# A change to a kernel

A Trainium2 kernel in Tile for eight cores. Each change is traced through the code before it is run; then its result is given, and at the end why.

## The inputs

From the reference program:

~~~python
kernel_name = 'mk_xattn_ffn_d1_seqx_r8_136057'
~~~

The reference program's inputs, by name, type and shape, before any split over the cores:

~~~text
x: bfloat16 [16, 128, 256]
ctx_1024: bfloat16 [16, 128, 128]
fside_BxSx2_0: bfloat16 [16, 128, 2]
L0_xattn_Wq: bfloat16 [256, 256]
L0_xattn_Wkv: bfloat16 [128, 512]
L0_xattn_Wout: bfloat16 [256, 256]
L0_xattn_bout: bfloat16 [256]
L0_ffn_W1: bfloat16 [1024, 256]
L0_ffn_b1: bfloat16 [1024]
L0_ffn_W2: bfloat16 [256, 1024]
L0_ffn_b2: bfloat16 [256]
L0_ffn_s_act1: bfloat16 [1]
L0_ffn_s_act2: bfloat16 [1]
~~~

## The kernel

This version passes the check below.

~~~python
import math
import concourse.bass as bass
from concourse import mybir
F32 = mybir.dt.float32
BF16 = mybir.dt.bfloat16
I32 = mybir.dt.int32
ALU = mybir.AluOpType
ACTF = mybir.ActivationFunctionType
AX = mybir.AxisListType
MAGIC = 1.5 * 2.0**23
NB = 2
CORES = ("core_a", "core_b", "hbm")
GROUPS = [list(range(8))]
SCALE = 1.0 / math.sqrt(8.0)
DEN_LO, DEN_HI = 1e-15, 1e15
def input_shard_spec():
    return {
        "x": (CORES, None, None),
        "ctx_1024": (CORES, None, None),
        "fside_BxSx2_0": (CORES, None, None),
        "L0_ffn_W1": (CORES, None),
        "L0_ffn_W2": (None, CORES),
    }
def kernel(tc, ins, outs):
    nc = tc.nc
    x, ctx, pos = ins["x"], ins["ctx_1024"], ins["fside_BxSx2_0"]
    Wq, Wkv, Wout, bout = (ins["L0_xattn_" + k] for k in ("Wq", "Wkv", "Wout", "bout"))
    W1, b1, W2, b2 = (ins["L0_ffn_" + k] for k in ("W1", "b1", "W2", "b2"))
    s1, s2 = ins["L0_ffn_s_act1"], ins["L0_ffn_s_act2"]
    out = outs[0]
    v, act, pool, pe = nc.vector, nc.scalar, nc.gpsimd, nc.tensor
    with (
        tc.tile_pool(name="sb", bufs=1) as sb,
        tc.tile_pool(name="work", bufs=2) as wk,
        tc.tile_pool(name="psl", bufs=2, space=bass.MemoryType.PSUM) as psl,
        tc.tile_pool(name="psm", bufs=2, space=bass.MemoryType.PSUM) as psm,
        tc.tile_pool(name="pso", bufs=1, space=bass.MemoryType.PSUM) as pso,
    ):
        def T(shape, dt, name):
            return sb.tile(shape, dt, name=name)
        def mm_ps(shape, dt, name):
            return psm.tile(shape, dt, name=name, tag="mm")
        x_sb = T([128, NB, 256], BF16, "x_sb")
        ctx_sb = T([128, NB, 128], BF16, "ctx_sb")
        pos_sb = T([128, NB, 2], BF16, "pos_sb")
        wq_sb = T([128, 2, 256], BF16, "wq_sb")
        wkv_sb = T([128, 512], BF16, "wkv_sb")
        wo_sb = T([128, 2, 256], BF16, "wo_sb")
        w12 = T([128, 2, 256], BF16, "w12")
        b1_sb = T([8, 128], BF16, "b1_sb")
        b2_sb = T([128, 256], BF16, "b2_sb")
        bo_sb = T([1, 256], BF16, "bo_sb")
        ss = T([128, 2], BF16, "ss")
        ident = T([128, 128], BF16, "ident")
        m16 = T([128, 4, 4], BF16, "m16")
        m4 = T([128, 4], BF16, "m4")
        mask = T([128, 4, 128], BF16, "mask")
        neg192 = T([128, 256], BF16, "neg192")
        neg128 = T([128, 128], BF16, "neg128")
        ones_row = T([2, 128], BF16, "ones_row")
        c128 = T([128, 1], F32, "c128")
        c192 = T([128, 1], F32, "c192")
        magic = T([128, 2], F32, "magic")
        mhalf = T([128, 1], F32, "mhalf")
        s24 = T([24, 3, 8], BF16, "s24")
        s8 = T([24, 8], BF16, "s8")
        sel = T([24, 8, 128], BF16, "sel")
        vaug = T([128, NB, 32, 9], BF16, "vaug")
        avt = pso.tile([128, 512], F32, name="avt")
        xb = pso.tile([128, 512], F32, name="xb")
        av = avt[:, 0:288].rearrange("p (h e) -> p h e", e=9)
        def constants():
            v.memset(neg192[:], -192.0)
            v.memset(neg128[:], -128.0)
            pool.memset(ident[:], 1.0)
            pool.affine_select(out=ident[:], in_=ident[:], pattern=[[-1, 128]], base=0,
                               channel_multiplier=1, compare_op=ALU.is_equal, fill=0.0)
            v.memset(m16[:], 1.0)
            pool.affine_select(out=m16[:], in_=m16[:], pattern=[[-32, 4], [-8, 4]], base=0,
                               channel_multiplier=1, compare_op=ALU.is_ge, fill=0.0)
            pool.affine_select(out=m16[:], in_=m16[:], pattern=[[32, 4], [8, 4]], base=7,
                               channel_multiplier=-1, compare_op=ALU.is_ge, fill=0.0)
            v.memset(ones_row[:], 1.0)
            v.memset(c128[:], 128.0)
            v.memset(c192[:], 192.0)
            v.memset(magic[:, 0:1], MAGIC)
            v.memset(magic[:, 1:2], -MAGIC)
            v.memset(mhalf[:], -0.5)
            v.memset(vaug[:, :, :, 8:9], 1.0)
            v.memset(s24[:], 1.0)
            pool.affine_select(out=s24[:], in_=s24[:], pattern=[[-8, 3], [-1, 8]], base=0,
                               channel_multiplier=1, compare_op=ALU.is_equal, fill=0.0)
            v.tensor_reduce(out=m4[:], in_=m16[:].rearrange("p g j -> p j g"), axis=AX.X, op=ALU.max)
            pool.tensor_copy(mask[:], m4[:].unsqueeze(2).to_broadcast([128, 4, 128]))
            v.tensor_reduce(out=s8[:], in_=s24[:].rearrange("p i t -> p t i"), axis=AX.X, op=ALU.max)
            v.tensor_copy(sel[:], s8[:].unsqueeze(2).to_broadcast([24, 8, 128]))
        def warm(n, cols=224):
            for _ in range(n):
                pe.matmul(avt[:, 288:288 + cols], lhsT=neg128[:], rhs=neg192[:, 0:cols], start=True, stop=True)
        ang = T([128, NB, 2, 2, 2, 2], F32, "ang")
        angk = T([128, NB, 2, 8], F32, "angk")
        sck = T([128, NB, 2, 16, 8], BF16, "sck")
        scq = T([128, NB, 2, 16, 8], BF16, "scq")
        def angles():
            pos_bc = pos_sb[:].unsqueeze(3).to_broadcast([128, NB, 2, 2])
            for c in range(2):
                for f in range(2):
                    v.tensor_scalar(out=ang[:, :, c, :, f], in0=pos_bc, scalar1=(1.0, 0.01)[f] / (2 * math.pi),
                                    scalar2=(0.25, 0.0)[c], op0=ALU.mult, op1=ALU.add)
            angv = ang[:].rearrange("n b c p f s -> n b c (p f s)")
            v.tensor_scalar(out=angk[:], in0=angv, scalar1=MAGIC, scalar2=-MAGIC, op0=ALU.add, op1=ALU.add)
            v.tensor_tensor(out=angk[:], in0=angv, in1=angk[:], op=ALU.subtract)
            for b in range(NB):
                act.activation(sck[:, b], angk[:, b].unsqueeze(2).to_broadcast([128, 2, 16, 8]), ACTF.Sin, scale=2 * math.pi)
        def scale_tables(eng, b):
            eng.tensor_scalar(out=scq[:, b], in0=sck[:, b], scalar1=rstd[:, b:b + 1], scalar2=None, op0=ALU.mult)
        xn = T([128, NB, 256], BF16, "xn")
        mv = T([128, NB, 2], F32, "mv")
        rstd = T([128, NB], F32, "rstd")
        sts = T([128, NB, 6], F32, "sts")
        def ln1_aggr(b):
            v.bn_aggr(mv[:, b], sts[:, b])
        def ln1_rstd(b):
            v.tensor_scalar(out=rstd[:, b:b + 1], in0=mv[:, b, 1:2], scalar1=1e-5, scalar2=None, op0=ALU.add)
            pool.tensor_tensor(out=rstd[:, b:b + 1], in0=rstd[:, b:b + 1], in1=mhalf[:], op=ALU.pow)
        def ln1(b):
            ln1_aggr(b)
            ln1_rstd(b)
        def center(eng, b):
            eng.tensor_scalar(out=xn[:, b], in0=x_sb[:, b], scalar1=mv[:, b, 0:1], scalar2=None, op0=ALU.subtract)
        tabs = T([128, NB, 2, 2, 128], BF16, "tabs")
        xT = T([128, NB, 2, 128], BF16, "xT")
        cT = T([128, NB, 128], BF16, "cT")
        kblk = T([128, NB, 2, 4, 128], BF16, "kblk")
        qprod = T([128, NB, 2, 2, 128], BF16, "qprod")
        kprod = T([128, NB, 2, 2, 128], BF16, "kprod")
        kr = T([128, NB, 2, 128], BF16, "kr")
        wks = T([128, 256], BF16, "wks")
        wqs = T([128, 512], BF16, "wqs")
        wq_flat = wq_sb[:].rearrange("p k m -> p (k m)")
        def swap(eng, dst, src, s):
            d = dst.rearrange("p (m s) -> p m s", s=2)[:, :, s:s + 1]
            o = src.rearrange("p (m s) -> p m s", s=2)[:, :, 1 - s:2 - s]
            if s == 0:
                eng.tensor_scalar(out=d, in0=o, scalar1=-1.0, scalar2=None, op0=ALU.mult)
            else:
                eng.tensor_copy(d, o)
        def tables(b, which):
            tps = mm_ps([128, len(which), 2, 128], BF16, f"tabps{b}{which[0]}")
            for n, i in enumerate(which):
                for c in range(2):
                    pe.transpose(tps[:, n, c], (scq, sck)[i][:, b, c].rearrange("n r d -> n (r d)"), ident[:])
            return tps
        def k_tables():
            tps = mm_ps([128, NB, 2, 128], BF16, "ktabps")
            for b in range(NB):
                for c in range(2):
                    pe.transpose(tps[:, b, c], sck[:, b, c].rearrange("n r d -> n (r d)"), ident[:])
            return tps
        def x_transpose(b):
            xtp = mm_ps([128, 2, 128], BF16, f"xtp{b}")
            for k in range(2):
                pe.transpose(xtp[:, k], xn[:, b, k * 128:(k + 1) * 128], ident[:])
            return xtp
        def k_proj(ps, b, t):
            for s in range(2):
                pe.matmul(ps[:, s], lhsT=(wkv_sb, wks)[s][:, t * 128:(t + 1) * 128], rhs=cT[:, b], start=True, stop=True)
        def q_proj(ps, b, t):
            for s in range(2):
                for k in range(2):
                    w = wq_flat if s == 0 else wqs[:]
                    pe.matmul(ps[:, s], lhsT=w[:, k * 256 + t * 128:k * 256 + (t + 1) * 128], rhs=xT[:, b, k],
                              start=(k == 0), stop=(k == 1))
        def rot(dst, ps, b, i, t):
            v.tensor_tensor(out=dst[:, b, t], in0=ps, in1=tabs[:, b, i], op=ALU.mult)
        def rot2(dst, ps, b, i):
            v.tensor_tensor(out=dst[:, b], in0=ps, in1=tabs[:, b, i].unsqueeze(1).to_broadcast([128, 2, 2, 128]), op=ALU.mult)
        qr = T([128, NB, 2, 128], BF16, "qr")
        def q_add(b, t0, t1):
            v.tensor_tensor(out=qr[:, b, t0:t1], in0=qprod[:, b, t0:t1, 0], in1=qprod[:, b, t0:t1, 1], op=ALU.add)
        def k_add(b, t0, t1):
            v.tensor_tensor(out=kr[:, b, t0:t1], in0=kprod[:, b, t0:t1, 0], in1=kprod[:, b, t0:t1, 1], op=ALU.add)
        def k_mask(eng, b, t0, t1):
            n = t1 - t0
            eng.tensor_tensor(out=kblk[:, b, t0:t1], in0=kr[:, b, t0:t1].unsqueeze(2).to_broadcast([128, n, 4, 128]),
                              in1=mask[:].unsqueeze(1).to_broadcast([128, n, 4, 128]), op=ALU.mult)
        def v_proj(b):
            vps = mm_ps([128, 256], F32, f"vps{b}")
            pe.matmul(vps[:], lhsT=cT[:, b], rhs=wkv_sb[:, 256:512], start=True, stop=True)
            return vps
        def v_copy(eng, b, vps):
            (eng.tensor_copy if eng is v else eng.copy)(vaug[:, b, :, 0:8], vps[:].rearrange("n (h e) -> n h e", e=8))
        mx = T([128, 2], BF16, "mx")
        mxall = T([128, 8, 2], BF16, "mxall")
        wpay = T([128, 512], BF16, "wpay")
        w1a = T([128, 8, 256], BF16, "w1a")
        w2a = T([128, 8, 256], BF16, "w2a")
        sf = T([128, 2], F32, "sf")
        rsf = T([128, 2], F32, "rsf")
        s1sq = T([128, 2], F32, "s1sq")
        sw = T([128, 2], F32, "sw")
        inv = T([128, 2], F32, "inv")
        sc = T([128, 2], F32, "sc")
        isc = T([128, 2], F32, "isc")
        cc = T([128, 1], F32, "cc")
        b2f = T([128, 256], F32, "b2f")
        b1i = T([128, 8], F32, "b1i")
        b1p = T([128, 3, 8], BF16, "b1p")
        b1T = T([24, 128], BF16, "b1T")
        def bcast(dst, src, stream):
            with tc.collective(replica_groups=GROUPS, shared_outs=[dst], sems=1, stream=stream) as c:
                (recv,) = c.sems
                c.remote_dma_broadcast_einops(dst, src, remote_sem=recv, repeat="R p f -> S p R f")
                c.wait_inc(recv, 16, acquire=[dst])
        def absmax():
            v.tensor_reduce(out=mx[:], in_=w12[:], axis=AX.X, op=ALU.max, apply_absolute_value=True)
            bcast(mxall[:], mx[:], "mx")
        def scales_pre():
            pool.tensor_copy(sf[:], ss[:])
            pool.tensor_tensor(out=s1sq[:, 0:1], in0=sf[:, 0:1], in1=sf[:, 0:1], op=ALU.mult)
            pool.tensor_scalar(out=s1sq[:, 1:2], in0=s1sq[:, 0:1], scalar1=1e-5, scalar2=None, op0=ALU.mult)
        def scales_pre2():
            v.reciprocal(rsf[:], sf[:])
        wi = T([128, 2, 256], BF16, "wi")
        mx2 = T([128, 2], BF16, "mx2")
        m1 = T([2, 1], F32, "m1")
        md = T([2, 2], BF16, "md")
        def scale_a():
            v.tensor_reduce(out=mx2[:], in_=mxall[:].rearrange("p r w -> p w r"), axis=AX.X, op=ALU.max)
            mt = mm_ps([2, 128], BF16, "mt")
            pe.transpose(mt[:], mx2[:], ident[:])
            return mt
        def scale_b(mt):
            v.tensor_reduce(out=m1[:], in_=mt[:], axis=AX.X, op=ALU.max)
            v.tensor_scalar(out=md[:], in0=ident[0:2, 0:2], scalar1=m1[:], scalar2=None, op0=ALU.mult)
            mbc = mm_ps([128, 2], F32, "mbc")
            pe.matmul(mbc[:], lhsT=ones_row[:], rhs=md[:], start=True, stop=True)
            return mbc
        def scale_c(mbc):
            v.tensor_scalar(out=sw[:], in0=mbc[:], scalar1=1.0 / 7.0, scalar2=None, op0=ALU.mult)
            v.reciprocal(inv[:], sw[:])
        def quant():
            for i in range(2):
                v.tensor_scalar(out=wi[:, i], in0=w12[:, i], scalar1=inv[:, i:i + 1], scalar2=192.0, op0=ALU.mult, op1=ALU.add)
        def w_transpose():
            wps = mm_ps([128, 4, 128], BF16, "wps")
            for i in range(2):
                for k in range(2):
                    pe.transpose(wps[:, 2 * i + k], wi[:, i, k * 128:(k + 1) * 128], ident[:])
            return wps
        def send_w(wps, between):
            v.tensor_scalar(out=wpay[:], in0=wps[:].rearrange("p i f -> p (i f)"), scalar1=-192.0, scalar2=None, op0=ALU.add)
            with tc.collective(replica_groups=GROUPS, shared_outs=[w1a[:], w2a[:]], sems=2, stream="w") as c:
                r1, r2 = c.sems
                c.remote_dma_broadcast_einops(w1a[:], wpay[:, 0:256], remote_sem=r1, repeat="R p f -> S p R f")
                c.remote_dma_broadcast_einops(w2a[:], wpay[:, 256:512], remote_sem=r2, repeat="R p f -> S p R f")
                between()
                c.wait_inc(r1, 16, acquire=[w1a[:]])
                c.wait_inc(r2, 16, acquire=[w2a[:]])
        def scales_post():
            v.tensor_tensor(out=sc[:], in0=sf[:], in1=sw[:], op=ALU.mult)
            v.tensor_tensor(out=cc[:], in0=sc[:, 0:1], in1=rsf[:, 1:2], op=ALU.mult)
            v.reciprocal(isc[:], sc[:])
        def b1_transpose():
            b1t = mm_ps([128, 8], BF16, "b1t")
            pe.transpose(b1t[:], b1_sb[:], ident[0:8, 0:8])
            v.tensor_copy(b1i[:], b1t[:])
        def b1_steps(eng):
            def int1():
                eng.tensor_scalar(out=b1i[:], in0=b1i[:], scalar1=isc[:, 0:1], scalar2=2.0**31, op0=ALU.mult, op1=ALU.min)
            def int2():
                eng.tensor_scalar(out=b1i[:], in0=b1i[:], scalar1=-(2.0**31), scalar2=MAGIC, op0=ALU.max, op1=ALU.add)
            def int3():
                eng.tensor_scalar(out=b1i[:], in0=b1i[:], scalar1=-MAGIC, scalar2=None, op0=ALU.add)
            def part(i):
                return lambda: eng.tensor_copy(b1p[:, i], b1i[:])
            def rest(i):
                return lambda: eng.tensor_tensor(out=b1i[:], in0=b1i[:], in1=b1p[:, i], op=ALU.subtract)
            return [int1, int2, int3, part(0), rest(0), part(1), rest(1), part(2)]
        def b1_rows():
            ps = mm_ps([24, 128], BF16, "b1Tp")
            pe.transpose(ps[:], b1p[:].rearrange("p i t -> p (i t)"), ident[:])
            v.tensor_copy(b1T[:], ps[:])
        def b2_int():
            act.activation(b2f[:], b2_sb[:], ACTF.Identity, scale=isc[:, 1:2], bias=magic[:, 0:1])
            act.activation(b2f[:], b2f[:], ACTF.Identity, bias=magic[:, 1:2])
        def b2_clip():
            v.tensor_scalar(out=b2f[:], in0=b2f[:], scalar1=2.0**31, scalar2=-(2.0**31), op0=ALU.min, op1=ALU.max)
        every = [T([128, 8, 258], BF16, f"every{b}") for b in range(NB)]
        at = T([128, NB, 32, 8], BF16, "at")
        rden = T([128, NB, 32], F32, "rden")
        atT = T([128, NB, 2, 128], BF16, "atT")
        wTs = [T([128, 8, 128], BF16, f"wT{i}") for i in range(4)]
        def norm_r(b, lo, hi):
            v.reciprocal(rden[:, b, lo:hi], av[:, lo:hi, 8])
        def norm_m(b, lo, hi):
            v.tensor_tensor(out=at[:, b, lo:hi], in0=av[:, lo:hi, 0:8],
                            in1=rden[:, b, lo:hi].unsqueeze(2).to_broadcast([128, hi - lo, 8]), op=ALU.mult)
        def norm(b, lo, hi):
            norm_r(b, lo, hi)
            norm_m(b, lo, hi)
        def at_transpose(b, t):
            ps = mm_ps([128, 128], BF16, "atT_ps")
            pe.transpose(ps[:], at[:, b, 16 * t:16 * t + 16].rearrange("p h e -> p (h e)"), ident[:])
            return ps
        def at_copy(b, t, ps):
            v.tensor_copy(atT[:, b, t], ps[:])
        split_q = {(0, 0), (0, 1)}
        def logits(b, gg):
            lg = psl.tile([128, 2, 4, 128], F32, name="lg", tag="lg")
            for j in range(4):
                for g2 in range(2):
                    g = gg * 2 + g2
                    t, r = g // 4, g % 4
                    terms = [qprod[32 * r:32 * r + 32, b, t, s] for s in range(2)] if (b, t) in split_q else [qr[32 * r:32 * r + 32, b, t]]
                    for n, rhs in enumerate(terms):
                        pe.matmul(lg[:, g2, j], lhsT=kblk[32 * r:32 * r + 32, b, t, j], rhs=rhs,
                                  start=(n == 0), stop=(n == len(terms) - 1))
            return lg
        def expw(b, gg, lg):
            act.activation(wTs[gg][:], lg[:].rearrange("p a j q -> p (a j) q"), ACTF.Exp, scale=SCALE)
        def av_mm(b, gg):
            for h8 in range(8):
                h = gg * 8 + h8
                pe.matmul(av[:, h], lhsT=wTs[gg][:, h8], rhs=vaug[:, b, h], start=True, stop=True)
        def attn_safe(b):
            for g in range(8):
                t, r = g // 4, g % 4
                lg = psl.tile([128, 4, 128], F32, name="lgs", tag="lg")
                terms = [qprod[32 * r:32 * r + 32, b, t, s] for s in range(2)] if (b, t) in split_q else [qr[32 * r:32 * r + 32, b, t]]
                for n, lhsT in enumerate(terms):
                    pe.matmul(lg[:], lhsT=lhsT, rhs=kblk[32 * r:32 * r + 32, b, t], start=(n == 0), stop=(n == len(terms) - 1))
                mrow = wk.tile([128, 4], F32, name="mrow")
                v.tensor_reduce(out=mrow[:], in_=lg[:], axis=AX.X, op=ALU.max)
                ls = wk.tile([128, 4, 128], F32, name="ls")
                v.tensor_tensor(out=ls[:], in0=lg[:], in1=mrow[:].unsqueeze(2).to_broadcast([128, 4, 128]), op=ALU.subtract)
                wr = wk.tile([128, 4, 128], BF16, name="wr")
                act.activation(wr[:], ls[:], ACTF.Exp, scale=SCALE)
                wtp = mm_ps([128, 4, 128], BF16, "wtp")
                for j in range(4):
                    pe.transpose(wtp[:, j], wr[:, j], ident[:])
                wT = wk.tile([128, 4, 128], BF16, name="wTs")
                v.tensor_copy(wT[:], wtp[:])
                for j in range(4):
                    h = g * 4 + j
                    pe.matmul(av[:, h], lhsT=wT[:, j], rhs=vaug[:, b, h], start=True, stop=True)
            norm(b, 0, 32)
            for t in range(2):
                at_copy(b, t, at_transpose(b, t))
        class S:
            pass
        def flag(b):
            q = S()
            q.hq = {}
            q.mine = wk.tile([128, 258], BF16, name="mine")
            rc = wk.tile([128, 32], F32, name="rc")
            v.memset(q.mine[:, 257:258], 0.0)
            pool.tensor_scalar(out=rc[:], in0=rden[:, b], scalar1=1.0 / DEN_HI, scalar2=1.0 / DEN_LO, op0=ALU.max, op1=ALU.min)
            pool.tensor_tensor(out=rc[:], in0=rc[:], in1=rden[:, b], op=ALU.subtract)
            q.rc = rc
            return q
        def flag2(q):
            v.tensor_reduce(out=q.mine[:, 256:257], in_=q.rc[:], axis=AX.X, op=ALU.max, apply_absolute_value=True)
        def out_proj_a(q, b):
            q.x2p = xb[:, 256 * b:256 * b + 256]
            pe.matmul(q.x2p, lhsT=ident[:], rhs=x_sb[:, b], start=True, stop=False)
            pe.matmul(q.x2p, lhsT=ones_row[0:1], rhs=bo_sb[:], start=False, stop=False)
            pe.matmul(q.x2p, lhsT=atT[:, b, 0], rhs=wo_sb[:, 0], start=False, stop=False)
        def out_proj_b(q, b):
            pe.matmul(q.x2p, lhsT=atT[:, b, 1], rhs=wo_sb[:, 1], start=False, stop=True)
        def ln2_st(q):
            q.st = wk.tile([128, 6], F32, name="st")
            v.bn_stats(q.st[:], q.x2p)
        def ln2_ag(q):
            q.mv2 = wk.tile([128, 2], F32, name="mv2")
            v.bn_aggr(q.mv2[:], q.st[:])
        def ln2_stats(q, b):
            ln2_st(q)
            ln2_ag(q)
        def ln2_rs_pool_a(q):
            q.rs = wk.tile([128, 1], F32, name="rs")
            v.tensor_scalar(out=q.rs[:], in0=q.mv2[:, 1:2], scalar1=s1sq[:, 0:1], scalar2=s1sq[:, 1:2], op0=ALU.mult, op1=ALU.add)
        def ln2_rs_pool_b(q):
            pool.tensor_tensor(out=q.rs[:], in0=q.rs[:], in1=mhalf[:], op=ALU.pow)
        def ln2_rs(q):
            mv2 = q.mv2
            rs = q.rs = wk.tile([128, 1], F32, name="rs")
            act.activation(rs[:], mv2[:, 1:2], ACTF.Ln, scale=s1sq[:, 0:1], bias=s1sq[:, 1:2])
            act.activation(rs[:], rs[:], ACTF.Exp, scale=-0.5)
        def ln2_nmean(q):
            q.nm = wk.tile([128, 1], F32, name="nm")
            v.tensor_scalar(out=q.nm[:], in0=q.mv2[:, 0:1], scalar1=-1.0, scalar2=None, op0=ALU.mult)
        def ln2_nb(q):
            q.nb = wk.tile([128, 1], F32, name="nb")
            v.tensor_scalar(out=q.nb[:], in0=q.nm[:], scalar1=q.rs[:], scalar2=c192[:], op0=ALU.mult, op1=ALU.add)
        def ln2_quant(q, eng):
            q.xq = wk.tile([128, 256], BF16, name="xq")
            if eng is act:
                act.activation(q.xq[:], q.x2p, ACTF.Identity, scale=q.rs[:], bias=q.nb[:])
            else:
                v.tensor_scalar(out=q.xq[:], in0=q.x2p, scalar1=q.rs[:], scalar2=q.nb[:], op0=ALU.mult, op1=ALU.add)
        def resid(q):
            q.x2b = wk.tile([128, 256], F32, name="x2b")
            v.scalar_tensor_tensor(out=q.x2b[:], in0=b2f[:], scalar=sc[:, 1:2], in1=q.x2p, op0=ALU.mult, op1=ALU.add)
        def hp_bias(q):
            q.hp = psl.tile([128, 2, 4, 128], F32, name="hp", tag="lg")
            for hh in range(2):
                pe.matmul(q.hp[:, hh], lhsT=b1T[:], rhs=sel[:, 4 * hh:4 * hh + 4], start=True, stop=False)
        def xq_transpose(q):
            ps = mm_ps([128, 2, 128], F32, "xqT_ps")
            pe.matmul(ps[:], lhsT=ones_row[0:1], rhs=neg192[0:1, 0:256], start=True, stop=False)
            for k in range(2):
                pe.matmul(ps[:, k], lhsT=q.xq[:, k * 128:(k + 1) * 128], rhs=ident[:], start=False, stop=(k == 1))
            q.xqps = ps
        def xq_clip(q):
            q.xqT = wk.tile([128, 2, 128], BF16, name="xqT")
            v.tensor_scalar(out=q.xqT[:], in0=q.xqps[:], scalar1=-8.0, scalar2=7.0, op0=ALU.max, op1=ALU.min)
        def ffn1(q, hh):
            hp = q.hp[:, hh]
            for t4 in range(4):
                for k in range(2):
                    pe.matmul(hp[:, t4], lhsT=w1a[:, 4 * hh + t4, k * 128:(k + 1) * 128], rhs=q.xqT[:, k], start=False,
                              stop=(t4 == 3 and k == 1))
        def evac(q, hh, eng):
            hp = q.hp[:, hh]
            hq = q.hq[hh] = wk.tile([128, 4, 128], BF16, name=f"hq{hh}")
            if eng is act:
                act.activation(hq[:], hp, ACTF.Identity, scale=cc[:], bias=c128[:])
            else:
                v.tensor_scalar(out=hq[:], in0=hp, scalar1=cc[:], scalar2=128.0, op0=ALU.mult, op1=ALU.add)
        def clip(q, hh):
            if hh == 0:
                q.hc = wk.tile([128, 8, 128], BF16, name="hc")
            v.tensor_scalar(out=q.hc[:, 4 * hh:4 * hh + 4], in0=q.hq[hh][:], scalar1=128.0, scalar2=143.0, op0=ALU.max, op1=ALU.min)
        def ffn2_pre(q):
            q.op = mm_ps([128, 256], F32, "op")
            for t in range(8):
                pe.matmul(q.op[:], lhsT=neg128[:], rhs=w2a[:, t], start=(t == 0), stop=False)
        def ffn2(q, hh):
            for t in range(4 * hh, 4 * hh + 4):
                pe.matmul(q.op[:], lhsT=q.hc[:, t], rhs=w2a[:, t], start=False, stop=(t == 7))
        def send(q, b):
            v.scalar_tensor_tensor(out=q.mine[:, 0:256], in0=q.op[:], scalar=sc[:, 1:2], in1=q.x2b[:], op0=ALU.mult, op1=ALU.add)
            bcast(every[b][:], q.mine[:], f"b{b}")
            nc.sync.dma_start(out=out.rearrange("(r b) n d -> n r b d", b=NB)[:, :, b], in_=every[b][:, :, 0:256])
        def finish(b):
            q = flag(b)
            flag2(q)
            out_proj_a(q, b)
            out_proj_b(q, b)
            ln2_stats(q, b)
            ln2_nmean(q)
            ln2_rs(q)
            ln2_nb(q)
            resid(q)
            ln2_quant(q, act)
            hp_bias(q)
            xq_transpose(q)
            xq_clip(q)
            ffn2_pre(q)
            for hh in range(2):
                ffn1(q, hh)
                evac(q, hh, act)
                clip(q, hh)
            for hh in range(2):
                ffn2(q, hh)
            send(q, b)
        with tc.manual_schedule():
            nc.sync.dma_start(out=pos_sb[:], in_=pos.rearrange("b n d -> n b d"))
            nc.sync.dma_start(out=x_sb[:], in_=x.rearrange("b n d -> n b d"))
            nc.sync.dma_start(out=ctx_sb[:], in_=ctx.rearrange("b n d -> n b d"))
            nc.sync.dma_start(out=wkv_sb[:], in_=Wkv[:, :])
            nc.sync.dma_start(out=wq_sb[:], in_=Wq.rearrange("(k p) m -> p k m", p=128))
            nc.sync.dma_start(out=w12[:, 0], in_=W1[:, :])
            nc.sync.dma_start(out=w12[:, 1].rearrange("p (r f) -> p r f", r=2), in_=W2.rearrange("(r p) f -> p r f", p=128))
            nc.sync.dma_start(out=ss[:, 0:1], in_=s1[:].partition_broadcast(128))
            nc.sync.dma_start(out=ss[:, 1:2], in_=s2[:].partition_broadcast(128))
            nc.sync.dma_start(out=wo_sb[:], in_=Wout.rearrange("(k p) m -> p k m", p=128))
            nc.sync.dma_start(out=bo_sb[:], in_=bout[:].unsqueeze(0))
            nc.sync.dma_start(out=b1_sb[:], in_=b1[:].rearrange("(t p) -> t p", t=8))
            nc.sync.dma_start(out=b2_sb[:], in_=b2[:].partition_broadcast(128))
            constants()
            warm(14)
            angles()
            v.bn_stats(sts[:, 0], x_sb[:, 0])
            ln1(0)
            center(v, 0)
            ctp = mm_ps([128, NB, 128], BF16, "ctp")
            for b in range(NB):
                pe.transpose(ctp[:, b], ctx_sb[:, b], ident[:])
            act.copy(cT[:], ctp[:])
            tk = k_tables()
            act.copy(tabs[:, :, 1], tk[:])
            swap(v, wks[:], wkv_sb[:, 0:256], 0)
            swap(v, wks[:], wkv_sb[:, 0:256], 1)
            xtp = x_transpose(0)
            act.copy(xT[:, 0], xtp[:])
            act.preload_act_table_set("natural_log_exp_and_others")
            swap(v, wqs[:], wq_flat, 0)
            swap(pool, wqs[:], wq_flat, 1)
            k0a = mm_ps([128, 2, 128], F32, "k0a")
            k_proj(k0a, 0, 0)
            warm(1)
            scale_tables(v, 0)
            tq0 = tables(0, [0])
            qps0 = psl.tile([128, 2, 128], F32, name="qps0", tag="lg")
            q_proj(qps0, 0, 0)
            rot(kprod, k0a[:], 0, 1, 0)
            v.tensor_copy(tabs[:, 0, 0], tq0[:, 0])
            k_add(0, 0, 1)
            rot(qprod, qps0[:], 0, 0, 0)
            k_mask(v, 0, 0, 1)
            k0b = mm_ps([128, 2, 128], F32, "k0b")
            k_proj(k0b, 0, 1)
            xbv = [xb[:, 256 * t:256 * t + 256].rearrange("p (s q) -> p s q", s=2) for t in range(2)]
            q_proj(xbv[0], 0, 1)
            vps = v_proj(0)
            v_copy(act, 0, vps)
            scales_pre()
            v.bn_stats(sts[:, 1], x_sb[:, 1])
            rot(kprod, k0b[:], 0, 1, 1)
            warm(6)
            lg0 = logits(0, 0)
            expw(0, 0, lg0)
            ln1_aggr(1)
            rot(qprod, xbv[0], 0, 0, 1)
            center(v, 1)
            k_add(0, 1, 2)
            ln1_rstd(1)
            k_mask(v, 0, 1, 2)
            lg1 = logits(0, 1)
            expw(0, 1, lg1)
            k_proj(xbv[1], 1, 0)
            k1b = mm_ps([128, 2, 128], F32, "k1b")
            k_proj(k1b, 1, 1)
            xtp = x_transpose(1)
            v.tensor_copy(xT[:, 1], xtp[:])
            warm(2)
            av_mm(0, 0)
            lg2 = logits(0, 2)
            expw(0, 2, lg2)
            rot(kprod, xbv[1], 1, 1, 0)
            rot(kprod, k1b[:], 1, 1, 1)
            scale_tables(v, 1)
            k_add(1, 0, 2)
            q_proj(xbv[0], 1, 0)
            q_proj(xbv[1], 1, 1)
            tq1 = tables(1, [0])
            lg3 = logits(0, 3)
            expw(0, 3, lg3)
            k_mask(pool, 1, 1, 2)
            v.tensor_copy(tabs[:, 1, 0], tq1[:, 0])
            rot(qprod, xbv[0], 1, 0, 0)
            rot(qprod, xbv[1], 1, 0, 1)
            q_add(1, 0, 2)
            k_mask(v, 1, 0, 1)
            av_mm(0, 1)
            vps = v_proj(1)
            warm(2)
            av_mm(0, 2)
            lg4 = logits(1, 0)
            expw(1, 0, lg4)
            absmax()
            norm_r(0, 0, 16)
            norm_m(0, 0, 16)
            v_copy(v, 1, vps)
            av_mm(0, 3)
            lg5 = logits(1, 1)
            expw(1, 1, lg5)
            norm_r(0, 16, 32)
            a0 = at_transpose(0, 0)
            at_copy(0, 0, a0)
            norm_m(0, 16, 32)
            warm(1)
            av_mm(1, 0)
            q0 = flag(0)
            lg6 = logits(1, 2)
            expw(1, 2, lg6)
            scales_pre2()
            mt = scale_a()
            mbc = scale_b(mt)
            scale_c(mbc)
            quant()
            a1 = at_transpose(0, 1)
            at_copy(0, 1, a1)
            wps = w_transpose()
            warm(2)
            av_mm(1, 1)
            norm_r(1, 0, 16)
            send_w(wps, lambda: None)
            norm_m(1, 0, 16)
            lg7 = logits(1, 3)
            expw(1, 3, lg7)
            out_proj_a(q0, 0)
            out_proj_b(q0, 0)
            a0 = at_transpose(1, 0)
            at_copy(1, 0, a0)
            scales_post()
            ln2_st(q0)
            b1_transpose()
            b1s = b1_steps(v)
            b1s[0]()
            ln2_ag(q0)
            b1s[1]()
            ln2_nmean(q0)
            warm(2)
            av_mm(1, 2)
            norm_r(1, 16, 24)
            b1s[2]()
            norm_m(1, 16, 24)
            b1s[3]()
            b1s[4]()
            warm(3)
            av_mm(1, 3)
            norm_r(1, 24, 32)
            b1s[5]()
            norm_m(1, 24, 32)
            b1s[6]()
            a1 = at_transpose(1, 1)
            at_copy(1, 1, a1)
            b1s[7]()
            q1 = flag(1)
            out_proj_a(q1, 1)
            out_proj_b(q1, 1)
            ln2_rs(q0)
            ln2_nb(q0)
            ln2_quant(q0, act)
            ln2_st(q1)
            ln2_ag(q1)
            ln2_nmean(q1)
            ln2_rs(q1)
            b1_rows()
            xq_transpose(q0)
            xq_clip(q0)
            hp_bias(q0)
            ln2_nb(q1)
            ln2_quant(q1, act)
            ffn1(q0, 0)
            evac(q0, 0, act)
            xq_transpose(q1)
            xq_clip(q1)
            hp_bias(q1)
            ffn1(q0, 1)
            evac(q0, 1, v)
            ffn1(q1, 0)
            evac(q1, 0, act)
            clip(q0, 0)
            b2_int()
            clip(q0, 1)
            ffn1(q1, 1)
            evac(q1, 1, v)
            b2_clip()
            resid(q0)
            ffn2_pre(q0)
            ffn2(q0, 0)
            ffn2(q0, 1)
            flag2(q0)
            send(q0, 0)
            clip(q1, 0)
            clip(q1, 1)
            resid(q1)
            flag2(q1)
            ffn2_pre(q1)
            ffn2(q1, 0)
            ffn2(q1, 1)
            send(q1, 1)
        fl = T([128, 8], BF16, "fl")
        v.tensor_tensor(out=fl[:], in0=every[0][:, :, 256], in1=every[1][:, :, 256], op=ALU.max)
        fb = T([128, 1], BF16, "fb")
        v.tensor_scalar(out=fl[:], in0=fl[:], scalar1=0.0, scalar2=None, op0=ALU.not_equal)
        v.tensor_reduce(out=fb[:], in_=fl[:], axis=AX.X, op=ALU.max)
        ftp = mm_ps([1, 128], BF16, "ftp")
        pe.transpose(ftp[:], fb[:], ident[:])
        fi = T([1, 1], I32, "fi")
        v.tensor_reduce(out=fi[:], in_=ftp[:], axis=AX.X, op=ALU.max)
        rv = nc.values_load(fi[:], min_val=0, max_val=1)
        with tc.If(rv > 0):
            for b in range(NB):
                attn_safe(b)
                finish(b)
~~~

## The check

Each version is built for the chip and then run in the instruction-level simulator with its race detector on. The run must end, and the outputs must be finite and agree with the reference within bounds. A version can fail by a data race, a semaphore race, a deadlock, NaN or inf, wrong values, a read of memory that it has not written, or a refusal by the build. The simulator fills memory that was never written with NaN and refuses most reads of bytes that still belong to an earlier tile. Tile gives a tile its slot at its first write; tiles of one tag take their slots in the order in which the code first writes them, while other ready work may be reordered; a deadlock over slots is found when the kernel is built.

## Change 1, to the kernel above

~~~diff
--- before.py
+++ after.py
@@ -33,13 +33,12 @@
         tc.tile_pool(name="sb", bufs=1) as sb,
         tc.tile_pool(name="work", bufs=2) as wk,
         tc.tile_pool(name="psl", bufs=2, space=bass.MemoryType.PSUM) as psl,
-        tc.tile_pool(name="psm", bufs=2, space=bass.MemoryType.PSUM) as psm,
-        tc.tile_pool(name="pso", bufs=1, space=bass.MemoryType.PSUM) as pso,
+        tc.tile_pool(name="psm", bufs=1, space=bass.MemoryType.PSUM) as psm,
     ):
         def T(shape, dt, name):
             return sb.tile(shape, dt, name=name)
-        def mm_ps(shape, dt, name):
-            return psm.tile(shape, dt, name=name, tag="mm")
+        def mm_ps(shape, dt, name, bank="M"):
+            return psm.tile(shape, dt, name=name, tag="bank" + bank)
         x_sb = T([128, NB, 256], BF16, "x_sb")
         ctx_sb = T([128, NB, 128], BF16, "ctx_sb")
         pos_sb = T([128, NB, 2], BF16, "pos_sb")
@@ -66,9 +65,9 @@
         s8 = T([24, 8], BF16, "s8")
         sel = T([24, 8, 128], BF16, "sel")
         vaug = T([128, NB, 32, 9], BF16, "vaug")
-        avt = pso.tile([128, 512], F32, name="avt")
-        xb = pso.tile([128, 512], F32, name="xb")
-        av = avt[:, 0:288].rearrange("p (h e) -> p h e", e=9)
+        avs = {}
+        def av_bank(b, bank):
+            avs[b] = mm_ps([128, 32, 9], F32, f"av{b}", bank)
         def constants():
             v.memset(neg192[:], -192.0)
             v.memset(neg128[:], -128.0)
@@ -94,9 +93,9 @@
             pool.tensor_copy(mask[:], m4[:].unsqueeze(2).to_broadcast([128, 4, 128]))
             v.tensor_reduce(out=s8[:], in_=s24[:].rearrange("p i t -> p t i"), axis=AX.X, op=ALU.max)
             v.tensor_copy(sel[:], s8[:].unsqueeze(2).to_broadcast([24, 8, 128]))
-        def warm(n, cols=224):
+        def warm(n, dst):
             for _ in range(n):
-                pe.matmul(avt[:, 288:288 + cols], lhsT=neg128[:], rhs=neg192[:, 0:cols], start=True, stop=True)
+                pe.matmul(dst, lhsT=neg128[:], rhs=neg192[:], start=True, stop=True)
         ang = T([128, NB, 2, 2, 2, 2], F32, "ang")
         angk = T([128, NB, 2, 8], F32, "angk")
         sck = T([128, NB, 2, 16, 8], BF16, "sck")
@@ -145,20 +144,20 @@
                 eng.tensor_scalar(out=d, in0=o, scalar1=-1.0, scalar2=None, op0=ALU.mult)
             else:
                 eng.tensor_copy(d, o)
-        def tables(b, which):
-            tps = mm_ps([128, len(which), 2, 128], BF16, f"tabps{b}{which[0]}")
+        def tables(b, which, bank="M"):
+            tps = mm_ps([128, len(which), 2, 128], BF16, f"tabps{b}{which[0]}", bank)
             for n, i in enumerate(which):
                 for c in range(2):
                     pe.transpose(tps[:, n, c], (scq, sck)[i][:, b, c].rearrange("n r d -> n (r d)"), ident[:])
             return tps
-        def k_tables():
-            tps = mm_ps([128, NB, 2, 128], BF16, "ktabps")
+        def k_tables(bank):
+            tps = mm_ps([128, NB, 2, 128], BF16, "ktabps", bank)
             for b in range(NB):
                 for c in range(2):
                     pe.transpose(tps[:, b, c], sck[:, b, c].rearrange("n r d -> n (r d)"), ident[:])
             return tps
-        def x_transpose(b):
-            xtp = mm_ps([128, 2, 128], BF16, f"xtp{b}")
+        def x_transpose(b, bank="M"):
+            xtp = mm_ps([128, 2, 128], BF16, f"xtp{b}", bank)
             for k in range(2):
                 pe.transpose(xtp[:, k], xn[:, b, k * 128:(k + 1) * 128], ident[:])
             return xtp
@@ -184,8 +183,8 @@
             n = t1 - t0
             eng.tensor_tensor(out=kblk[:, b, t0:t1], in0=kr[:, b, t0:t1].unsqueeze(2).to_broadcast([128, n, 4, 128]),
                               in1=mask[:].unsqueeze(1).to_broadcast([128, n, 4, 128]), op=ALU.mult)
-        def v_proj(b):
-            vps = mm_ps([128, 256], F32, f"vps{b}")
+        def v_proj(b, bank="M"):
+            vps = mm_ps([128, 256], F32, f"vps{b}", bank)
             pe.matmul(vps[:], lhsT=cT[:, b], rhs=wkv_sb[:, 256:512], start=True, stop=True)
             return vps
         def v_copy(eng, b, vps):
@@ -242,8 +241,8 @@
         def quant():
             for i in range(2):
                 v.tensor_scalar(out=wi[:, i], in0=w12[:, i], scalar1=inv[:, i:i + 1], scalar2=192.0, op0=ALU.mult, op1=ALU.add)
-        def w_transpose():
-            wps = mm_ps([128, 4, 128], BF16, "wps")
+        def w_transpose(bank="X"):
+            wps = mm_ps([128, 4, 128], BF16, "wps", bank)
             for i in range(2):
                 for k in range(2):
                     pe.transpose(wps[:, 2 * i + k], wi[:, i, k * 128:(k + 1) * 128], ident[:])
@@ -292,9 +291,9 @@
         atT = T([128, NB, 2, 128], BF16, "atT")
         wTs = [T([128, 8, 128], BF16, f"wT{i}") for i in range(4)]
         def norm_r(b, lo, hi):
-            v.reciprocal(rden[:, b, lo:hi], av[:, lo:hi, 8])
+            v.reciprocal(rden[:, b, lo:hi], avs[b][:, lo:hi, 8])
         def norm_m(b, lo, hi):
-            v.tensor_tensor(out=at[:, b, lo:hi], in0=av[:, lo:hi, 0:8],
+            v.tensor_tensor(out=at[:, b, lo:hi], in0=avs[b][:, lo:hi, 0:8],
                             in1=rden[:, b, lo:hi].unsqueeze(2).to_broadcast([128, hi - lo, 8]), op=ALU.mult)
         def norm(b, lo, hi):
             norm_r(b, lo, hi)
@@ -303,11 +302,19 @@
             ps = mm_ps([128, 128], BF16, "atT_ps")
             pe.transpose(ps[:], at[:, b, 16 * t:16 * t + 16].rearrange("p h e -> p (h e)"), ident[:])
             return ps
+        def at_transpose2(b):
+            ps = mm_ps([128, 2, 128], BF16, "atT2_ps")
+            for t in range(2):
+                pe.transpose(ps[:, t], at[:, b, 16 * t:16 * t + 16].rearrange("p h e -> p (h e)"), ident[:])
+            return ps
+        def at_copy2(b, ps):
+            v.tensor_copy(atT[:, b], ps[:])
         def at_copy(b, t, ps):
             v.tensor_copy(atT[:, b, t], ps[:])
         split_q = {(0, 0), (0, 1)}
-        def logits(b, gg):
+        def logits(b, gg, nwarm=0):
             lg = psl.tile([128, 2, 4, 128], F32, name="lg", tag="lg")
+            warm(nwarm, lg[:, 0, 0:2])
             for j in range(4):
                 for g2 in range(2):
                     g = gg * 2 + g2
@@ -322,8 +329,9 @@
         def av_mm(b, gg):
             for h8 in range(8):
                 h = gg * 8 + h8
-                pe.matmul(av[:, h], lhsT=wTs[gg][:, h8], rhs=vaug[:, b, h], start=True, stop=True)
+                pe.matmul(avs[b][:, h], lhsT=wTs[gg][:, h8], rhs=vaug[:, b, h], start=True, stop=True)
         def attn_safe(b):
+            av_bank(b, "P")
             for g in range(8):
                 t, r = g // 4, g % 4
                 lg = psl.tile([128, 4, 128], F32, name="lgs", tag="lg")
@@ -343,15 +351,18 @@
                 v.tensor_copy(wT[:], wtp[:])
                 for j in range(4):
                     h = g * 4 + j
-                    pe.matmul(av[:, h], lhsT=wT[:, j], rhs=vaug[:, b, h], start=True, stop=True)
+                    pe.matmul(avs[b][:, h], lhsT=wT[:, j], rhs=vaug[:, b, h], start=True, stop=True)
             norm(b, 0, 32)
             for t in range(2):
                 at_copy(b, t, at_transpose(b, t))
         class S:
             pass
-        def flag(b):
+        def new_q():
             q = S()
             q.hq = {}
+            return q
+        def flag(b, q=None):
+            q = q or new_q()
             q.mine = wk.tile([128, 258], BF16, name="mine")
             rc = wk.tile([128, 32], F32, name="rc")
             v.memset(q.mine[:, 257:258], 0.0)
@@ -361,8 +372,8 @@
             return q
         def flag2(q):
             v.tensor_reduce(out=q.mine[:, 256:257], in_=q.rc[:], axis=AX.X, op=ALU.max, apply_absolute_value=True)
-        def out_proj_a(q, b):
-            q.x2p = xb[:, 256 * b:256 * b + 256]
+        def out_proj_a(q, b, bank="X"):
+            q.x2p = mm_ps([128, 256], F32, f"x2p{b}", bank)[:]
             pe.matmul(q.x2p, lhsT=ident[:], rhs=x_sb[:, b], start=True, stop=False)
             pe.matmul(q.x2p, lhsT=ones_row[0:1], rhs=bo_sb[:], start=False, stop=False)
             pe.matmul(q.x2p, lhsT=atT[:, b, 0], rhs=wo_sb[:, 0], start=False, stop=False)
@@ -402,12 +413,13 @@
         def resid(q):
             q.x2b = wk.tile([128, 256], F32, name="x2b")
             v.scalar_tensor_tensor(out=q.x2b[:], in0=b2f[:], scalar=sc[:, 1:2], in1=q.x2p, op0=ALU.mult, op1=ALU.add)
-        def hp_bias(q):
+        def hp_bias(q, nwarm=0):
             q.hp = psl.tile([128, 2, 4, 128], F32, name="hp", tag="lg")
+            warm(nwarm, q.hp[:, 0, 0:2])
             for hh in range(2):
                 pe.matmul(q.hp[:, hh], lhsT=b1T[:], rhs=sel[:, 4 * hh:4 * hh + 4], start=True, stop=False)
-        def xq_transpose(q):
-            ps = mm_ps([128, 2, 128], F32, "xqT_ps")
+        def xq_transpose(q, bank="M"):
+            ps = mm_ps([128, 2, 128], F32, "xqT_ps", bank)
             pe.matmul(ps[:], lhsT=ones_row[0:1], rhs=neg192[0:1, 0:256], start=True, stop=False)
             for k in range(2):
                 pe.matmul(ps[:, k], lhsT=q.xq[:, k * 128:(k + 1) * 128], rhs=ident[:], start=False, stop=(k == 1))
@@ -432,8 +444,8 @@
             if hh == 0:
                 q.hc = wk.tile([128, 8, 128], BF16, name="hc")
             v.tensor_scalar(out=q.hc[:, 4 * hh:4 * hh + 4], in0=q.hq[hh][:], scalar1=128.0, scalar2=143.0, op0=ALU.max, op1=ALU.min)
-        def ffn2_pre(q):
-            q.op = mm_ps([128, 256], F32, "op")
+        def ffn2_pre(q, bank="Q"):
+            q.op = mm_ps([128, 256], F32, "op", bank)
             for t in range(8):
                 pe.matmul(q.op[:], lhsT=neg128[:], rhs=w2a[:, t], start=(t == 0), stop=False)
         def ffn2(q, hh):
@@ -480,7 +492,8 @@
             nc.sync.dma_start(out=b1_sb[:], in_=b1[:].rearrange("(t p) -> t p", t=8))
             nc.sync.dma_start(out=b2_sb[:], in_=b2[:].partition_broadcast(128))
             constants()
-            warm(14)
+            w0 = psl.tile([128, 256], F32, name="w0", tag="lg")
+            warm(11, w0[:])
             angles()
             v.bn_stats(sts[:, 0], x_sb[:, 0])
             ln1(0)
@@ -489,181 +502,178 @@
             for b in range(NB):
                 pe.transpose(ctp[:, b], ctx_sb[:, b], ident[:])
             act.copy(cT[:], ctp[:])
-            tk = k_tables()
+            tk = k_tables("X")
             act.copy(tabs[:, :, 1], tk[:])
             swap(v, wks[:], wkv_sb[:, 0:256], 0)
             swap(v, wks[:], wkv_sb[:, 0:256], 1)
-            xtp = x_transpose(0)
+            xtp = x_transpose(0, "P")
             act.copy(xT[:, 0], xtp[:])
             act.preload_act_table_set("natural_log_exp_and_others")
             swap(v, wqs[:], wq_flat, 0)
             swap(pool, wqs[:], wq_flat, 1)
-            k0a = mm_ps([128, 2, 128], F32, "k0a")
+            k0a = mm_ps([128, 2, 128], F32, "k0a", "Q")
             k_proj(k0a, 0, 0)
-            warm(1)
             scale_tables(v, 0)
+            warm(1, w0[:])
             tq0 = tables(0, [0])
-            qps0 = psl.tile([128, 2, 128], F32, name="qps0", tag="lg")
-            q_proj(qps0, 0, 0)
+            q0a = psl.tile([128, 2, 128], F32, name="q0a", tag="lg")
+            q_proj(q0a, 0, 0)
+            k0b = mm_ps([128, 2, 128], F32, "k0b", "X")
+            k_proj(k0b, 0, 1)
+            q0b = mm_ps([128, 2, 128], F32, "q0b", "P")
+            q_proj(q0b, 0, 1)
             rot(kprod, k0a[:], 0, 1, 0)
             v.tensor_copy(tabs[:, 0, 0], tq0[:, 0])
             k_add(0, 0, 1)
-            rot(qprod, qps0[:], 0, 0, 0)
+            rot(qprod, q0a[:], 0, 0, 0)
             k_mask(v, 0, 0, 1)
-            k0b = mm_ps([128, 2, 128], F32, "k0b")
-            k_proj(k0b, 0, 1)
-            xbv = [xb[:, 256 * t:256 * t + 256].rearrange("p (s q) -> p s q", s=2) for t in range(2)]
-            q_proj(xbv[0], 0, 1)
             vps = v_proj(0)
+            k1a = mm_ps([128, 2, 128], F32, "k1a", "Q")
+            k_proj(k1a, 1, 0)
             v_copy(act, 0, vps)
+            raw = {}
+            for nm, ps in (("k0b", k0b), ("q0b", q0b), ("k1a", k1a)):
+                raw[nm] = T([128, 2, 128], BF16, "raw_" + nm)
+                act.copy(raw[nm][:], ps[:])
             scales_pre()
             v.bn_stats(sts[:, 1], x_sb[:, 1])
-            rot(kprod, k0b[:], 0, 1, 1)
-            warm(6)
-            lg0 = logits(0, 0)
+            absmax()
+            lg0 = logits(0, 0, 4)
             expw(0, 0, lg0)
             ln1_aggr(1)
-            rot(qprod, xbv[0], 0, 0, 1)
+            rot(kprod, raw["k0b"][:], 0, 1, 1)
+            rot(qprod, raw["q0b"][:], 0, 0, 1)
+            ln1_rstd(1)
             center(v, 1)
             k_add(0, 1, 2)
-            ln1_rstd(1)
             k_mask(v, 0, 1, 2)
-            lg1 = logits(0, 1)
+            lg1 = logits(0, 1, 3)
             expw(0, 1, lg1)
-            k_proj(xbv[1], 1, 0)
-            k1b = mm_ps([128, 2, 128], F32, "k1b")
+            k1b = mm_ps([128, 2, 128], F32, "k1b", "X")
             k_proj(k1b, 1, 1)
             xtp = x_transpose(1)
             v.tensor_copy(xT[:, 1], xtp[:])
-            warm(2)
+            av_bank(0, "P")
             av_mm(0, 0)
             lg2 = logits(0, 2)
             expw(0, 2, lg2)
-            rot(kprod, xbv[1], 1, 1, 0)
+            rot(kprod, raw["k1a"][:], 1, 1, 0)
+            scale_tables(v, 1)
             rot(kprod, k1b[:], 1, 1, 1)
-            scale_tables(v, 1)
+            tq1 = tables(1, [0])
+            q1 = mm_ps([128, 2, 2, 128], F32, "q1", "Q")
+            q_proj(q1[:, 0], 1, 0)
+            q_proj(q1[:, 1], 1, 1)
+            v.tensor_copy(tabs[:, 1, 0], tq1[:, 0])
             k_add(1, 0, 2)
-            q_proj(xbv[0], 1, 0)
-            q_proj(xbv[1], 1, 1)
-            tq1 = tables(1, [0])
             lg3 = logits(0, 3)
             expw(0, 3, lg3)
             k_mask(pool, 1, 1, 2)
-            v.tensor_copy(tabs[:, 1, 0], tq1[:, 0])
-            rot(qprod, xbv[0], 1, 0, 0)
-            rot(qprod, xbv[1], 1, 0, 1)
-            q_add(1, 0, 2)
+            vps = v_proj(1, "X")
+            rot(qprod, q1[:, 0], 1, 0, 0)
             k_mask(v, 1, 0, 1)
+            q_add(1, 0, 1)
             av_mm(0, 1)
-            vps = v_proj(1)
-            warm(2)
             av_mm(0, 2)
-            lg4 = logits(1, 0)
+            lg4 = logits(1, 0, 2)
             expw(1, 0, lg4)
-            absmax()
-            norm_r(0, 0, 16)
-            norm_m(0, 0, 16)
+            mt = scale_a()
             v_copy(v, 1, vps)
+            mbc = scale_b(mt)
+            rot(qprod, q1[:, 1], 1, 0, 1)
             av_mm(0, 3)
-            lg5 = logits(1, 1)
+            scale_c(mbc)
+            scales_pre2()
+            quant()
+            q_add(1, 1, 2)
+            lg5 = logits(1, 1, 2)
             expw(1, 1, lg5)
-            norm_r(0, 16, 32)
-            a0 = at_transpose(0, 0)
-            at_copy(0, 0, a0)
-            norm_m(0, 16, 32)
-            warm(1)
+            norm_r(0, 0, 32)
+            wps = w_transpose()
+            norm_m(0, 0, 32)
+            av_bank(1, "Q")
             av_mm(1, 0)
             q0 = flag(0)
-            lg6 = logits(1, 2)
+            send_w(wps, lambda: None)
+            lg6 = logits(1, 2, 2)
             expw(1, 2, lg6)
-            scales_pre2()
-            mt = scale_a()
-            mbc = scale_b(mt)
-            scale_c(mbc)
-            quant()
-            a1 = at_transpose(0, 1)
-            at_copy(0, 1, a1)
-            wps = w_transpose()
-            warm(2)
+            a0 = at_transpose2(0)
+            at_copy2(0, a0)
+            scales_post()
+            out_proj_a(q0, 0, "P")
+            out_proj_b(q0, 0)
             av_mm(1, 1)
-            norm_r(1, 0, 16)
-            send_w(wps, lambda: None)
-            norm_m(1, 0, 16)
-            lg7 = logits(1, 3)
-            expw(1, 3, lg7)
-            out_proj_a(q0, 0)
-            out_proj_b(q0, 0)
-            a0 = at_transpose(1, 0)
-            at_copy(1, 0, a0)
-            scales_post()
-            ln2_st(q0)
             b1_transpose()
             b1s = b1_steps(v)
             b1s[0]()
+            ln2_st(q0)
+            b1s[1]()
+            lg7 = logits(1, 3, 2)
+            expw(1, 3, lg7)
             ln2_ag(q0)
-            b1s[1]()
+            b1s[2]()
             ln2_nmean(q0)
-            warm(2)
             av_mm(1, 2)
-            norm_r(1, 16, 24)
-            b1s[2]()
-            norm_m(1, 16, 24)
+            norm_r(1, 0, 24)
             b1s[3]()
+            norm_m(1, 0, 24)
             b1s[4]()
-            warm(3)
+            a0 = at_transpose(1, 0)
+            at_copy(1, 0, a0)
+            q1_ = new_q()
+            out_proj_a(q1_, 1, "X")
             av_mm(1, 3)
             norm_r(1, 24, 32)
             b1s[5]()
             norm_m(1, 24, 32)
             b1s[6]()
             a1 = at_transpose(1, 1)
+            b1s[7]()
             at_copy(1, 1, a1)
-            b1s[7]()
-            q1 = flag(1)
-            out_proj_a(q1, 1)
-            out_proj_b(q1, 1)
+            flag(1, q1_)
+            out_proj_b(q1_, 1)
             ln2_rs(q0)
             ln2_nb(q0)
             ln2_quant(q0, act)
-            ln2_st(q1)
-            ln2_ag(q1)
-            ln2_nmean(q1)
-            ln2_rs(q1)
+            ln2_st(q1_)
+            ln2_ag(q1_)
+            ln2_rs(q1_)
+            ln2_nmean(q1_)
             b1_rows()
             xq_transpose(q0)
             xq_clip(q0)
-            hp_bias(q0)
-            ln2_nb(q1)
-            ln2_quant(q1, act)
+            hp_bias(q0, 4)
             ffn1(q0, 0)
             evac(q0, 0, act)
-            xq_transpose(q1)
-            xq_clip(q1)
-            hp_bias(q1)
+            ln2_nb(q1_)
+            ln2_quant(q1_, act)
+            xq_transpose(q1_, "Q")
+            xq_clip(q1_)
             ffn1(q0, 1)
             evac(q0, 1, v)
-            ffn1(q1, 0)
-            evac(q1, 0, act)
+            hp_bias(q1_)
+            ffn1(q1_, 0)
+            evac(q1_, 0, act)
             clip(q0, 0)
+            clip(q0, 1)
+            ffn1(q1_, 1)
+            evac(q1_, 1, v)
             b2_int()
-            clip(q0, 1)
-            ffn1(q1, 1)
-            evac(q1, 1, v)
             b2_clip()
             resid(q0)
-            ffn2_pre(q0)
+            flag2(q0)
+            ffn2_pre(q0, "M")
             ffn2(q0, 0)
             ffn2(q0, 1)
-            flag2(q0)
             send(q0, 0)
-            clip(q1, 0)
-            clip(q1, 1)
-            resid(q1)
-            flag2(q1)
-            ffn2_pre(q1)
-            ffn2(q1, 0)
-            ffn2(q1, 1)
-            send(q1, 1)
+            clip(q1_, 0)
+            clip(q1_, 1)
+            resid(q1_)
+            flag2(q1_)
+            ffn2_pre(q1_, "Q")
+            ffn2(q1_, 0)
+            ffn2(q1_, 1)
+            send(q1_, 1)
         fl = T([128, 8], BF16, "fl")
         v.tensor_tensor(out=fl[:], in0=every[0][:, :, 256], in1=every[1][:, :, 256], op=ALU.max)
         fb = T([128, 1], BF16, "fb")
~~~

### Trace

1. The diff in order.
 - Pools: `psm` goes from two slots to one; `pso` (`avt`, `xb`) goes. `mm_ps` takes a bank, giving tags `bankM`, `bankX`, `bankP`, `bankQ`.
 - `av_bank` makes a [128,32,9] F32 tile per batch; `warm` takes a destination.
 - `tables`, `k_tables`, `x_transpose`, `v_proj`, `w_transpose`, `out_proj_a`, `xq_transpose`, `ffn2_pre` take a bank.
 - `norm_r`, `norm_m`, `av_mm`, `attn_safe` use `avs[b]`; `at_transpose2`/`at_copy2` are new; `logits` and `hp_bias` may warm their own tile first.
 - `new_q` is split from `flag`.
 - Schedule: `w0` and `q0a` in tag `lg`; copies `raw` (k0b, q0b, k1a) in BF16; `absmax`, scale, quantise and `send_w` earlier; `q1_` replaces the old `q1`.

2. PSUM space. An `lg` tile [128,2,4,128] F32 is 4096 bytes, two banks; two slots make 4 banks. Four `bank*` tags with one slot each make 4. The total is 8, the count the Trainium skill gives. The largest `bank` tile is `q1`, 2·2·128·4 = 2048 bytes, exactly one bank; `av` is 32·9·4 = 1152. It fits with no spare bank.

3. Does any tile with one slot ask for its bank before the earlier tile's last reader appears? Bank M: `ctp` (read by `act.copy(cT`), `tq0` (read into `tabs[:, 0, 0]`), `vps` of batch 0 (`v_copy(act, 0, vps)`), `xtp` of batch 1 (`xT[:, 1]`), `tq1` (`tabs[:, 1, 0]`), `mt`, `mbc`. In `scale_b` the reduce of `mt` stands before the matmul into `mbc`, and `scale_c` reads `mbc` before the next M tile, `atT2_ps`. Then `b1t`, two `atT_ps`, `b1Tp`, `xqT_ps` of q0, `op` of q0, `ftp`: each is read before its successor's first write. Bank M has no cycle.

4. Bank X: `ktabps` is copied to `tabs[:, :, 1]`; `k0b` is copied to `raw`; `k1b` is read by `rot(kprod, k1b[:], 1, 1, 1)` before `v_proj(1, "X")`; that `vps` is read by `v_copy(v, 1, vps)` before `w_transpose`; `wps` is read first thing in `send_w`, before `out_proj_a(q1_, 1, "X")`. `x2p1` then stays to `resid(q1_)`, and no X tile follows in the manual part.

5. Bank P: `xtp0` is copied; `q0b` is copied to `raw` before `av_mm(0, 0)` first writes av0; av0 is last read by `norm_m(0, 0, 32)`, which stands before `out_proj_a(q0, 0, "P")`. `flag(0)` reads `rden`, not the bank. Bank Q: `k0a` is read by `rot(kprod, k0a[:]...)` before `k_proj(k1a, 1, 0)`; `k1a` is copied before `q1`; `rot(qprod, q1[:, 1], 1, 0, 1)` precedes `av_mm(1, 0)`; `norm_m(1, 24, 32)` precedes `xq_transpose(q1_, "Q")`, whose clip precedes `op`. Every release depends only on instructions earlier in the code, so ordered engine queues cannot form a loop here.

6. Tag `lg`: `w0` slot 0, `q0a` slot 1, lg0 slot 0 after the last `warm(1, w0[:])`, lg1 slot 1 after `rot(qprod, q0a[:]...)`. A middle trip: lg4 needs lg2, whose `expw(0, 2, lg2)` came earlier. Last: hp0 after lg6, hp1 after lg7. `w0` is never read, so its contents reach nothing.

7. Do the warm matmuls damage sums? `warm(nwarm, lg[:, 0, 0:2])` writes 2·128 = 256 columns of the tile's first bank, matching `neg192[:]`'s 256. Each `lg[:, g2, j]` then begins with `start=(n == 0)`; the skill page on PSUM says such a matmul clears bits over the bank and overwrites its elements. All j in 0..3 and both g2 are written. `hp_bias` likewise starts 512 columns per bank after the warm ones, and `ffn1` adds later. No warm value survives.

8. Is a full-array warm followed by a 32-row matmul in one bank a row-tile collision? In lg1, g2=0 gives g=2, r=2, rows 64–95. The warm uses all 128 rows, those included, so the two share row groups and are not disjoint row tiles running side by side; the TensorE page says matmuls start and complete in program order. The j loop alternates g2, but g2=0 and g2=1 sit in different banks, as before.

9. Accumulation groups. `x2p1` opens in X with `start=True` in `out_proj_a` and closes in `out_proj_b` after `av_mm(1, 3)` and two transposes. Those go to Q and M, so the bits of X are untouched. `x2p0` is alone in P. In `av`, each head is one `start=True, stop=True` matmul, and clearing bits leaves the other heads' data.

10. Partial `av` reads. `norm_r(1, 0, 24)` follows `av_mm(1, 2)`, so heads 0–23 are written; `av_mm(1, 3)` writes heads 24–31 in the same bank. This is one tile, and Tile orders a bank's accesses by two engines. `at_transpose(1, 0)` uses heads 0–15, the second 16–31 after `norm_m(1, 24, 32)`. For batch 0, all 32 heads precede `at_transpose2(0)`.

11. Writers before readers. `raw` entries are whole [128,2,128] copies before their `rot`. `scale_tables(v, 1)` follows `ln1_rstd(1)`; `x_transpose(1)` follows `center(v, 1)`. `q_add(1, 0, 1)` precedes lg4 (t=0); `q_add(1, 1, 2)` precedes lg6 (t=1), as does the pool `k_mask`. lg2 (t=1) has `raw["q0b"]`'s product and the second `k_mask`. `absmax` precedes `scale_a`; `quant` has `inv`; `scales_post` has `rsf` and precedes b1 step 0. All b1 steps 0–7 run in order before `b1_rows`. `flag(1, q1_)` keeps the object, since a plain instance is true.

12. Does the BF16 `raw` copy spoil values? It adds one rounding to projections whose rotated products are already BF16, in `qprod` and `kprod`. The effect is of the same size as existing rounding, so a tolerance failure is unlikely, though the bound is not printed.

13. Collectives: `mx` and `w` each fire once, in the same order, with their own semaphores; only their place moves. Pool work such as the `pow` of `ln1_rstd(1)` needs nothing that the awaited broadcast depends on, as `mx` comes from `w12` alone.

14. The fallback: `av_bank(b, "P")` follows x2p0's last reader; `wtp`, `atT_ps` and `xqT_ps` take M in turn, `x2p` X and `op` Q. Each tile's readers precede its successor. `mine` has been sent, and the other two-slot work tiles have been read for the last time, by then.

15. Weighing. The riskiest access is the reuse of bank Q by av1 over `q1`, closed by `rot(qprod, q1[:, 1], 1, 0, 1)` standing before `av_mm(1, 0)`. What doubt remains lies in the extra rounding and the warm writes inside `lg`. The forecast is a pass.

Verdict before the run: it passes the check (chance of passing: 84 in 100).

### Result

The version passed the check.

## Why change 1 passed

A near version read memory that it had not written, or went out of bounds:

~~~text
concourse.bass_interp.WorkerFailure: Worker process crashed during simulation: 1 (exit code 1), 2 (exit code 1), 3 (exit code 1)
Worker 1 raised RuntimeError: Attempt to read data for sbuf tensor rden_174 (id: 74) accessed memory that's partially uninitialized
(The other workers' errors are in this exception's `raised`, and on stderr.)
~~~

From that version to this one:

~~~diff
--- before.py
+++ after.py
@@ -358,7 +358,10 @@
         class S:
             pass
-        def flag(b):
+        def new_q():
             q = S()
             q.hq = {}
+            return q
+        def flag(b, q=None):
+            q = q or new_q()
             q.mine = wk.tile([128, 258], BF16, name="mine")
             rc = wk.tile([128, 32], F32, name="rc")
@@ -618,5 +621,5 @@
             a0 = at_transpose(1, 0)
             at_copy(1, 0, a0)
-            q1_ = flag(1)
+            q1_ = new_q()
             out_proj_a(q1_, 1, "X")
             av_mm(1, 3)
@@ -628,4 +631,5 @@
             b1s[7]()
             at_copy(1, 1, a1)
+            flag(1, q1_)
             out_proj_b(q1_, 1)
             ln2_rs(q0)
~~~

The place most easily broken is the reciprocal of the denominators, `rden`. Batch 1's heads are now normalised in two pieces: `norm_r(1, 0, 24)` and, only after `av_mm(1, 3)`, `norm_r(1, 24, 32)`. Meanwhile the output projection for batch 1 opens early, with `out_proj_a(q1_, 1, "X")` ahead of `av_mm(1, 3)`, and it needs a state object.

`flag` does more than make that object: its Pool `tensor_scalar` reads `rden[:, b]`, all 32 columns. The near version made the object with `q1_ = flag(1)` at the early place, where columns 24 to 31 of batch 1 had no writer yet. Its message fits: the `rden` tensor "accessed memory that's partially uninitialized". The message names no instruction, but of all the reads of `rden` the differing lines move only the two in `flag`, this one and the subtraction behind it, so the fault lies in the early `flag(1)`.

Here `q1_ = new_q()` gives a bare object early, and `flag(1, q1_)` stands after `norm_r(1, 24, 32)`, so Tile orders its reads after both of batch 1's writes. Those two writes, 24 and 8 columns, cover the 32. The rule is that of the check for most reads, `flag`'s reads of `rden` included: the read must follow a write of every byte it covers in program order. Outside `flag`, `q.mine` and `q.rc` are first used later, by `flag2(q1_)` and `send(q1_, 1)`.

The trace in hindsight. The deciding place was only half reached. Step 10 follows the split reads of `av` and the `at` halves, but not `flag`'s read of all 32 `rden` columns; step 11 says of `flag(1, q1_)` only that it "keeps the object", without setting it after `norm_r(1, 24, 32)`. Step 15 named bank Q as riskiest, not this.

Step 11's two claims on `q_add(1, 0, 1)` before lg4 and `q_add(1, 1, 2)` before lg6, recounted, both hold. Step 2's eight banks also recount correctly.

Step 9 is false in one count: between `out_proj_a(q1_, 1, "X")` and `out_proj_b(q1_, 1)` stands one transpose, `at_transpose(1, 1)`, not two, since `at_transpose(1, 0)` comes before the group opens; its conclusion that nothing else writes X holds. The pass settles the simulator side of step 12's rounding doubt and step 7's warm writes; the chip was not run.

To carry over. When a normalisation is done in pieces and a schedule change moves a helper between them, check every range the helper reads, not only the object it returns, against the writes already issued.
